# A change to a kernel

A Trainium2 kernel in Tile for eight cores. Each change is traced through the code before it is run; then its result is given, and at the end why.

## The inputs

From the reference program:

~~~python
kernel_name = 'mk_seq_preln_d1_jaxref_r8_647397'
~~~

The reference program's inputs, by name, type and shape, before any split over the cores:

~~~text
L0_attn_x: bfloat16 [1, 2048, 128]
L0_attn_W_in: bfloat16 [2564, 128]
L0_attn_dw_weight: bfloat16 [256, 4]
L0_attn_dw_bias: bfloat16 [256]
L0_attn_W_out: bfloat16 [128, 256]
L0_attn_skip: bfloat16 [256]
L0_attn_dt_bias: bfloat16 [4]
L0_attn_theta_raw: bfloat16 [4, 128]
L0_attn_k_raw: bfloat16 [4, 128]
L0_ffn_router_w: bfloat16 [128, 8]
L0_ffn_router_b: bfloat16 [8]
L0_ffn_sw1: bfloat16 [128, 256]
L0_ffn_sb1: bfloat16 [256]
L0_ffn_sw2: bfloat16 [256, 128]
L0_ffn_sb2: bfloat16 [128]
L0_ffn_rw1: bfloat16 [8, 128, 256]
L0_ffn_rb1: bfloat16 [8, 256]
L0_ffn_rw2: bfloat16 [8, 256, 128]
L0_ffn_rb2: bfloat16 [8, 128]
~~~

## The kernel

This version passes the check below. Parts that the changes do not touch are left out, as marked.

~~~python
import numpy as np
import ml_dtypes
import concourse.bass as bass
from concourse import mybir
BF = mybir.dt.bfloat16
H = mybir.dt.float16
F32 = mybir.dt.float32
AF = mybir.ActivationFunctionType
OP = mybir.AluOpType
HB = 0.2
DT_MIN, DT_MAX = 0.0001, 0.1
K_MAX = 0.5
LN_EPS = 1e-5
L2_EPS = 1e-8
NT = 16
NC = 32
NG = 4
def input_shard_spec():
    hd = ("core_a", "core_b")
    return {
        "L0_attn_dw_weight": (hd, None),
        "L0_attn_dw_bias": (hd,),
        "L0_attn_skip": (hd,),
        "L0_attn_dt_bias": (hd,),
        "L0_attn_theta_raw": (hd, "hbm"),
        "L0_attn_k_raw": (hd, "hbm"),
    }
def _consts():
    t = np.arange(128)
    c2, half, tau = t // 64, (t // 32) % 2, t % 32
    blk = (c2[:, None] == c2[None, :]) & (half[:, None] == half[None, :])
    tri = np.where(half[None, :] == 0, t[:, None] >= t[None, :], t[:, None] <= t[None, :]) & blk
    selr = np.zeros((128, 32))
    selr[t, np.where(half == 1, tau, 31 - tau)] = 1
    selm = np.zeros((128, 2, 2))
    selm[t, half, c2] = 1
    ee = np.zeros((128, 64))
    ee[t, t % 64] = 1
    mask = (c2[:, None] == c2[None, :]) & (t[None, :] >= t[:, None])
    mk16 = (t[:, None] % 32 == np.arange(16)[None, :])
    selc = np.zeros((128, 12))
    selc[32, [0, 2, 5, 6, 8]] = [1, -1, 1, 1, -1]
    selc[0, [1, 3, 4, 7, 9]] = [1, -1, -1, 1, -1]
    cf = np.concatenate([selr, selm.reshape(128, 4), ee, mk16, np.eye(128), selc], 1).astype(np.float32)
    ch = np.concatenate([np.eye(128), mask / 16.0, tri, ee], 1).astype(np.float16)
    cb = np.eye(128).astype(ml_dtypes.bfloat16)
    return cf, ch, cb
def kernel(tc, ins, outs):
    nc = tc.nc
    V, S, P, T = nc.vector, nc.scalar, nc.gpsimd, nc.tensor
# ... lines 51 to 57 left out
    with tc.sbuf_pool(name="sb", bufs=1) as sb, \
            tc.sbuf_pool(name="wk", bufs=2) as wk, \
            tc.tile_pool(name="pmm", bufs=3, space=bass.MemoryType.PSUM) as pmm, \
            tc.tile_pool(name="pe_", bufs=2, space=bass.MemoryType.PSUM) as pe_, \
            tc.tile_pool(name="pz", bufs=2, space=bass.MemoryType.PSUM) as pz, \
            tc.tile_pool(name="po", bufs=1, space=bass.MemoryType.PSUM) as po:
        def mm_tile(shape, dt=F32, nm="mm"):
            return pmm.tile(shape, dt, tag="mm", name=nm)
        def sc_tile(shape, dt=F32, nm="sc"):
            return pe_.tile(shape, dt, tag="e", name=nm)
        def z_tile(shape, dt=F32, nm="z"):
            return pz.tile(shape, dt, tag="z", name=nm)
        def o_tile(shape, dt=F32, nm="o"):
            return po.tile(shape, dt, tag="o", name=nm)
        def tsc(eng, o, a, s1, op0=OP.mult, s2=None, op1=None):
            if s2 is None:
                eng.tensor_scalar(out=o, in0=a, scalar1=s1, scalar2=None, op0=op0)
            else:
                eng.tensor_scalar(out=o, in0=a, scalar1=s1, scalar2=s2, op0=op0, op1=op1)
        def tt(eng, o, a, b, op=OP.mult):
            eng.tensor_tensor(out=o, in0=a, in1=b, op=op)
        def stt(eng, o, a, s, b, op0=OP.mult, op1=OP.add):
            eng.scalar_tensor_tensor(out=o, in0=a, scalar=s, in1=b, op0=op0, op1=op1)
        ms = tc.manual_schedule(engines={mybir.EngineType.PE, mybir.EngineType.Activation, mybir.EngineType.DVE, mybir.EngineType.Pool})
        ms.__enter__()
        W = g["W_in"]
        apid = nc.scalar.partition_id()
        ahead = apid // 2
        wdt = sb.tile([128, 1], BF, name="wdt")
        nc.scalar.dma_start(out=wdt[:], in_=W[bass.ds(512 + ahead, 1), :].rearrange("o d -> d o"))
        S.preload_act_table_set("natural_log_exp_and_others")
        cb = sb.tile([128, 128], BF, name="cb")
        nc.sync.dma_start(out=cb[:], in_=cb_d[:, :])
        idb = cb[:, :]
        xin = sb.tile([128, NT, 128], BF, name="xin")
        xv = g["x"][0].rearrange("(k p) d -> p k d", p=128)
        for q in range(4):
            nc.sync.dma_start(out=xin[:, 4 * q:4 * q + 4, :], in_=xv[:, 4 * q:4 * q + 4, :])
        tk = sb.tile([64, 2, 64], BF, name="tk")
        P.dma_start(out=tk[:, 0, :], in_=g["theta_raw"][0].partition_broadcast(64))
        P.dma_start(out=tk[:, 1, :], in_=g["k_raw"][0].partition_broadcast(64))
        cf = sb.tile([128, 256], F32, name="cf")
        nc.sync.dma_start(out=cf[:], in_=cf_d[:, :])
        dtb = sb.tile([128, 1], BF, name="dtb")
        nc.sync.dma_start(out=dtb[:], in_=g["dt_bias"][:].partition_broadcast(128))
        ch = sb.tile([128, 448], H, name="ch")
        nc.sync.dma_start(out=ch[:], in_=ch_d[:, :])
        selr = cf[:, 0:32]
        selm = cf[:, 32:36].rearrange("p (a b) -> p a b", a=2)
        ee = cf[:, 36:100]
        mk16 = cf[:, 100:116]
        idf = cf[:, 116:244]
        selc = cf[:, 244:256]
        idh = ch[:, 0:128]
        cmask = ch[:, 128:256]
        trih = ch[:, 256:384]
# ... lines 114 to 118 left out
        wxn = sb.tile([64, 128], BF, name="wxn")
        P.dma_start(out=wxn[:], in_=W[bass.ds(256 + head * 64, 64), :])
        wbc = sb.tile([128, 4, 128], BF, name="wbc")
        P.dma_start(out=wbc[:], in_=W[bass.ds(516 + head * 512, 512), :].rearrange("(g n) d -> n g d", n=128))
        dww = sb.tile([64, 4], BF, name="dww")
# ... lines 124 to 127 left out
        wn = sb.tile([64, 4, 128], BF, name="wn")
        for gi in range(4):
            nc.sync.dma_start(out=wn[:, gi, :], in_=W[bass.ds(516 + shead * 512 + snh * 64 + gi * 128, 64), :])
        dwb = sb.tile([1, 64], BF, name="dwb")
        nc.sync.dma_start(out=dwb[:], in_=g["dw_bias"][:].unsqueeze(0))
        skb = sb.tile([128, 64], BF, name="skb")
        nc.sync.dma_start(out=skb[:], in_=g["skip"][:].partition_broadcast(128))
        wzn = sb.tile([128, 2, 128], BF, name="wzn")
        nc.sync.dma_start(out=wzn[:], in_=W[0:256, :].rearrange("(k p) d -> p k d", p=128))
        won = sb.tile([128, 256], BF, name="won")
        nc.sync.dma_start(out=won[:], in_=g["W_out"][:, :])
        ones = sb.tile([128, 128], BF, name="ones")
        V.memset(ones[:], 1.0)
        ebase = sb.tile([128, 8], F32, name="ebase")
        V.memset(ebase[:], float(np.e))
        nhalf = sb.tile([128, 2], F32, name="nhalf")
        V.memset(nhalf[:], -0.5)
        XT = sb.tile([128, 4 + 2048], H, name="XT")
        V.memset(XT[:, 0:4], 0.0)
        E = sb.tile([64, 33, 33], F32, name="E")
        V.memset(E[:], 0.0)
        V.memset(E[:, :, 0:1], 1.0)
        FSf = [sb.tile([128, 8, 68], H, name=f"FSf{i}") for i in range(NG)]
        FSg = [sb.tile([128, 8, 68], H, name=f"FSg{i}") for i in range(NG)]
        for i in range(NG):
            V.memset(FSf[i][:, :, 32:34], 1.0)
            V.memset(FSg[i][:, :, 32:34], 0.0)
        WT = sb.tile([128, 9, 128], H, name="WT")
        FT = sb.tile([128, 33], F32, name="FT")
        GT = sb.tile([128, 33], F32, name="GT")
        V.memset(FT[:, 0:2], 1.0)
        V.memset(GT[:, 0:1], 0.0)
        V.memset(GT[:, 1:2], -HB)
        cc = sb.tile([128, 7], F32, name="cc")
        dt2 = sb.tile([128, 64], F32, name="dt2")
        V.memset(dt2[:], 0.0)
        ek = sb.tile([64, 2, 64], F32, name="ek")
        akr = sb.tile([64, 64], F32, name="akr")
        RR = sb.tile([64, NT, 64], F32, name="RR")
        cps = z_tile([128, 8], F32, "cps")
        dps = z_tile([128, 16], F32, "dps")
        xr = sb.tile([128, 2048], BF, name="xr")
        def raw(q):
            tp = mm_tile([128, 4, 128], BF, "tr")
            for j in range(4):
                T.transpose(tp[:, j, :], xin[:, 4 * q + j, :], idb)
            S.copy(xr[:, 512 * q:512 * q + 512], tp[:].rearrange("p a b -> p (a b)"))
        def dtmm(q):
            for j in range(4):
                k = 4 * q + j
                T.matmul(dps[:, k:k + 1], xr[:, 128 * k:128 * k + 128], wdt[:], start=True, stop=True)
        st = sb.tile([128, NT, 6], F32, name="st")
        mean = sb.tile([128, NT], F32, name="mean")
        rstd = sb.tile([128, NT], F32, name="rstd")
        nmr = sb.tile([128, NT], F32, name="nmr")
        xn = sb.tile([128, NT, 128], H, name="xn")
        nsw = sb.tile([128, 2], F32, name="nsw")
        lna = sb.tile([128, NT], F32, name="lna")
        lnb = sb.tile([128, NT], F32, name="lnb")
        def lnstat(lo, hi):
            sl = slice(lo, hi)
            me, mo = st[:, sl, 1], st[:, sl, 4]
            ve, vo = st[:, sl, 2], st[:, sl, 5]
            tt(V, lna[:, sl], me, mo, OP.subtract)
            tt(V, lnb[:, sl], ve, vo, OP.add)
            stt(V, lna[:, sl], lna[:, sl], 0.25, lna[:, sl], OP.mult, OP.mult)
            tsc(V, lnb[:, sl], lnb[:, sl], 1.0 / 128, OP.mult, LN_EPS, OP.add)
            tt(V, mean[:, sl], me, mo, OP.add)
            tt(V, lnb[:, sl], lnb[:, sl], lna[:, sl], OP.add)
            tsc(V, mean[:, sl], mean[:, sl], 0.5)
            S.activation(lnb[:, sl], lnb[:, sl], AF.Ln)
            S.activation(rstd[:, sl], lnb[:, sl], AF.Exp, scale=-0.5)
        def xn_act(k):
            S.activation(xn[:, k, :], xin[:, k, :], AF.Identity, scale=rstd[:, k:k + 1], bias=nmr[:, k:k + 1])
        def xn_dve(k):
            tsc(V, xn[:, k, :], xin[:, k, :], mean[:, k:k + 1], OP.subtract, rstd[:, k:k + 1], OP.mult)
        def xt_T(q):
            tp = sc_tile([128, 4, 128], H, "tp")
            for j in range(4):
                T.transpose(tp[:, j, :], xn[:, 4 * q + j, :], idh)
            return tp
        def xt_copy(q, tp):
            S.copy(XT[:, 4 + 512 * q:516 + 512 * q], tp[:].rearrange("p a b -> p (a b)"))
        raw(0)
        raw(1)
        S.activation(ek[:], tk[:], AF.Exp, scale=-1.0)
        S.activation(ek[:], ek[:], AF.Ln, bias=1.0)
        for k in range(8):
            V.bn_stats(out=st[:, k, :], in_=xin[:, k, :])
        raw(2)
        S.activation(ek[:], ek[:], AF.Exp, scale=-1.0)
        S.activation(akr[0:32, :], ek[0:32, 1, :], AF.Copy, scale=K_MAX)
        S.activation(akr[32:64, :], ek[32:64, 0, :], AF.Square, scale=float(np.pi))
        for k in range(8, 12):
            V.bn_stats(out=st[:, k, :], in_=xin[:, k, :])
        raw(3)
        lnstat(0, 8)
        for q in range(4):
            dtmm(q)
        for i in range(2):
            T.matmul(cps[64 * i:64 * i + 64, 0:6], akr[:], selc[0:64, 6 * i:6 * i + 6], start=True, stop=True, skip_group_check=True)
        T.matmul(cps[:, 6:7], ones[:], wdt[:], start=True, stop=True, skip_group_check=True)
        for k in range(12, 16):
            V.bn_stats(out=st[:, k, :], in_=xin[:, k, :])
        S.copy(nsw[:, 1:2], dtb[:])
        S.activation(nsw[:, 0:1], cps[:, 6:7], AF.Copy, scale=-1.0)
        lnstat(8, 16)
        S.copy(cc[:, 0:6], cps[:, 0:6])
        tsc(P, cc[64:128, 5:6], cc[64:128, 5:6], 0.0, OP.mult, -1.0, OP.add)
        tt(P, RR[:], akr[:].unsqueeze(1).to_broadcast([64, NT, 64]), mk16[0:64].unsqueeze(2).to_broadcast([64, NT, 64]))
        stt(V, nmr[:], mean[:], -1.0, rstd[:], OP.mult, OP.mult)
        cA, ck, cnA, cnk, ccd, cco = (cc[:, i:i + 1] for i in range(6))
        s1 = sb.tile([128, 2], F32, name="s1")
        t1 = sb.tile([128, 16], F32, name="t1")
        t2 = sb.tile([128, 16], F32, name="t2")
        t3 = sb.tile([128, 16], F32, name="t3")
        t4 = sb.tile([128, 16], F32, name="t4")
        def tables(eng):
            m = 1
            while m <= 16:
                Gm, Fm = GT[:, m:m + 1], FT[:, m:m + 1]
                Fr, Gr = FT[:, 1:m + 1], GT[:, 1:m + 1]
                tsc(eng, s1[:, 0:1], Gm, cnA)
                tsc(eng, s1[:, 1:2], Gm, cnk, OP.mult, Fm, OP.add)
                tsc(eng, t1[:, 0:m], Gr, s1[:, 0:1])
                tsc(eng, t2[:, 0:m], Gr, s1[:, 1:2])
                tsc(eng, t3[:, 0:m], Fr, Fm)
                tsc(eng, t4[:, 0:m], Fr, Gm)
                tt(eng, FT[:, m + 1:2 * m + 1], t3[:, 0:m], t1[:, 0:m], OP.add)
                tt(eng, GT[:, m + 1:2 * m + 1], t4[:, 0:m], t2[:, 0:m], OP.add)
                m *= 2
        wnh = sb.tile([64, 4, 128], H, name="wnh")
        By, Bv, Cy, Cv = (wnh[:, i, :] for i in range(4))
        wxh = sb.tile([64, 128], H, name="wxh")
        dwf = sb.tile([64, 4], F32, name="dwf")
        DG = sb.tile([64, 9, 64], H, name="DG")
        dwbh = sb.tile([1, 64], BF, name="dwbh")
        skh = sb.tile([128, 64], F32, name="skh")
        A64, nA64, nk64 = cc[0:64, 0:1], cc[0:64, 2:3], cc[0:64, 3:4]
        P.tensor_copy(out=dwf[:], in_=dww[:])
        P.tensor_copy(out=wnh[:], in_=wn[:])
        P.tensor_copy(out=wxh[:], in_=wxn[:])
        P.tensor_copy(out=dwbh[:], in_=dwb[:])
        tsc(P, skh[:], skb[:], 0.5)
        tsc(P, cc[:, 6:7], cc[:, 0:1], cnk)
        dA, dnA, dnk, dnkA, dn1 = (DG[:, i, :] for i in range(5))
        terms = [
# ... lines 275 to 284 left out
        WXT = sb.tile([128, 4, 64], H, name="WXT")
        GR = sb.tile([128, 2, 128], H, name="GR")
        dth = sb.tile([128, NT], H, name="dth")
        XDT = sb.tile([128, 2048], H, name="XDT")
        u = sb.tile([128, NT, 64], H, name="u")
        nrm = sb.tile([128, 2, NT], F32, name="nrm")
        scu = sb.tile([128, NT], F32, name="scu")
        sku = sb.tile([128, NT, 64], F32, name="sku")
        U = sb.tile([128, NT, 64], H, name="U")
        LD2 = sb.tile([128, NT, 64], H, name="LD2")
        WZT = sb.tile([128, 256], BF, name="WZT")
        WOT = sb.tile([128, 2, 128], BF, name="WOT")
        XTo = sb.tile([128, 256], H, name="XTo")
        sz = sb.tile([128, 2, 256], H, name="sz")
        b1T = sb.tile([128, 2, 9], F32, name="b1T")
        b1n = sb.tile([9, 256], BF, name="b1n")
        PP = sb.tile([64, 33, 33], H, name="PP")
        PTs = sb.tile([33, NC, 2, 32], H, name="PTs")
        TTT = sb.tile([33, 2, 128], H, name="TTT")
        dtT = sb.tile([64, 128], F32, name="dtT")
        def gram():
            gp = sc_tile([128, 2, 128], F32, "gp")
            for i in range(2):
                for j in range(2):
                    T.matmul(gp[:, i, :], wbc[:, 2 * i + j, :], wbc[:, 2 * i + j, :], start=(j == 0), stop=(j == 1))
            S.copy(GR[:], gp[:])
        dt = sb.tile([128, NT], F32, name="dt")
        stt(V, dt[:], mean[:], nsw[:, 0:1], dps[:])
        xn_dve(0)
        xn_dve(1)
        tt(V, dt[:], dt[:], rstd[:])
        gram()
        xn_dve(2)
        tsc(V, dt[:], dt[:], nsw[:, 1:2], OP.add, 20.0, OP.min)
        S.activation(dt[:], dt[:], AF.Exp)
        S.activation(dt[:], dt[:], AF.Ln, bias=1.0)
        xn_dve(3)
        tp0 = xt_T(0)
# ... lines 323 to 325 left out
        xn_dve(4)
        tsc(V, dt[:], dt[:], DT_MIN, OP.max, DT_MAX, OP.min)
        dl = sb.tile([128, 2, NT, 2], F32, name="dl")
        xn_dve(5)
        for hf in range(2):
            tt(V, dl[:, hf, :, :], dt[:].unsqueeze(2).to_broadcast([128, NT, 2]),
               selm[:, hf, :].unsqueeze(1).to_broadcast([128, NT, 2]))
        dcp = z_tile([64, 32], F32, "dcp")
        T.matmul(dcp[:], dl[:].rearrange("p a b c -> p (a b c)"), selr, start=True, stop=True)
        rho = sb.tile([64, 32], F32, name="rho")
        pf = sb.tile([64, 32], F32, name="pf")
        om = sb.tile([64, 32], F32, name="om")
        for k in range(14, 16):
            xn_act(k)
        V.tensor_copy(out=dth[:], in_=dt[:])
        V.tensor_copy(out=dt2[:, 0:16], in_=dt[:])
        tt(V, dt2[:, 32:48], dt[:], dt[:])
        xn_dve(6)
        tsc(V, om[:], dcp[:], -1.0 / HB, OP.mult, 1.0, OP.add)
        xn_dve(7)
        V.reciprocal(out=rho[:], in_=om[:])
        tp1 = xt_T(1)
        xt_copy(1, tp1)
        V.tensor_tensor_scan(out=pf[:], data0=om[:], data1=om[:], initial=1.0, op0=OP.mult, op1=OP.bypass)
        tsc(V, rho[:], rho[:], -1.0, OP.add)
        tables(P)
        nps = o_tile([128, 2, NT], F32, "nps")
        POOL_EN = (3, 5)
        ens, yps = {}, {}
        pairs = [(q, i) for q in range(4) for i in range(2)]
        def yp_mm(x):
            q, i = pairs[x]
            yp = mm_tile([128, 512], F32, "yp")
            T.matmul(yp[:], GR[:, i, :], XT[:, 4 + 512 * q:516 + 512 * q], start=True, stop=True)
            yps[x] = yp
            if x in POOL_EN:
                yc = wk.tile([128, 512], H, name="yc")
                S.copy(yc[:], yp[:])
                yps[x] = yc
        def en_mul(x):
            q, i = pairs[x]
            en = wk.tile([128, 512], H, name="en", bufs=4)
            tt(P if x in POOL_EN else V, en[:], yps[x][:], XT[:, 4 + 512 * q:516 + 512 * q])
            ens[x] = en
        def en_mm(x):
            q, i = pairs[x]
            for j in range(4):
                k = 4 * q + j
                T.matmul(nps[:, i, k:k + 1], ens[x][:, 128 * j:128 * j + 128], ones[:, 0:1], start=True, stop=True, skip_group_check=True)
        def ld(q):
            ldp = mm_tile([128, 4, 64], F32, "ldp")
            T.matmul(ldp[:], dtT[:], RR[:, 4 * q:4 * q + 4, :], start=True, stop=True)
            S.activation(LD2[:, 4 * q:4 * q + 4, :], ldp[:], AF.Ln, bias=1.0)
        def weights(k0):
            ks = list(range(k0, min(k0 + 4, 9)))
            wp = sc_tile([128, 4, 128], F32, "wp")
            for k in ks:
                for h2 in range(2):
                    ts_ = terms[k][h2]
                    for n, (src, dg) in enumerate(ts_):
                        T.matmul(wp[:, k - k0, 64 * h2:64 * h2 + 64], src, dg, start=(n == 0), stop=(n == len(ts_) - 1), skip_group_check=True)
            if k0 == 0:
                S.copy(WT[:, 0:4, :], wp[:])
            elif k0 == 4:
                S.copy(WT[:, 4:6, :], wp[:, 0:2, :])
                S.copy(WT[:, 6, 64:128], wp[:, 2, 64:128])
                S.copy(WT[:, 7, :], wp[:, 3, :])
            else:
                S.copy(WT[:, 8, 0:64], wp[:, 0, 0:64])
        def xdt(q):
            bc = mm_tile([128, 4, 128], F32, "bc")
            for j in range(4):
                k = 4 * q + j
                T.matmul(bc[:, j, :], dth[:, k:k + 1].to_broadcast([128, 128]), idh, start=True, stop=True)
            return lambda: tt(V, XDT[:, 512 * q:512 * q + 512], bc[:].rearrange("p a b -> p (a b)"), XT[:, 4 + 512 * q:516 + 512 * q])
        def conv(q):
            up = mm_tile([128, 8, 64], F32, "up")
            T.matmul(up[:], ones[0:1, 0:128], dwbh[:].unsqueeze(1).to_broadcast([1, 8, 64]), start=True, stop=False, skip_group_check=True)
            for k in range(8):
                tk0 = 4 + 128 * (8 * q + k)
                for j in range(4):
                    T.matmul(up[:, k, :], XT[:, tk0 - 3 + j:tk0 - 3 + j + 128], WXT[:, j, :], start=False, stop=(j == 3), skip_group_check=True)
            S.activation(u[:, 8 * q:8 * q + 8, :], up[:], AF.Silu)
        def fill():
            tp3 = xt_T(3)
            xt_copy(3, tp3)
            yp_mm(0)
            yp_mm(1)
            xn_dve(8)
            yield
            xn_dve(9)
            V.memset(WT[:, 6, 0:64], 0.0)
            V.memset(WT[:, 8, 64:128], 0.0)
            dtp = z_tile([64, 128], F32, "dtp")
            T.transpose(dtp[:], dt2[:], idf)
            S.copy(dtT[:], dtp[:])
            yield
            xn_dve(10)
            yield
            xn_dve(11)
            tp2 = xt_T(2)
            xt_copy(2, tp2)
            nc.sync.dma_start(out=XTo[:], in_=XT[:, bass.ds(4 + spid * 256, 256)])
            yp_mm(2)
            yield
            en_mul(0)
            yield
            en_mul(1)
            en_mm(0)
            yp_mm(3)
            for j in range(4):
                S.activation(DG[:, 5 + j, :], id64, AF.Copy, scale=dwf[:, j:j + 1])
            yield
            en_mul(2)
            yp_mm(6)
            yield
            en_mul(3)
            en_mul(6)
            en_mm(1)
            yp_mm(7)
            yield
            xp = sc_tile([128, 4, 64], F32, "xp")
            for j in range(4):
                T.matmul(xp[:, j, :], wxh[:], DG[:, 5 + j, :], start=True, stop=True)
            S.copy(WXT[:], xp[:])
            yield
            en_mul(7)
            en_mm(2)
            yp_mm(4)
            yield
            yp_mm(5)
            for i, sc_ in ((0, A64), (1, nA64), (2, nk64), (3, cc[0:64, 6:7])):
                S.activation(DG[:, i, :], id64, AF.Copy, scale=sc_)
            S.activation(DG[:, 4, :], id64, AF.Copy, scale=-1.0)
            yield
            en_mul(4)
            en_mul(5)
            en_mm(6)
            en_mm(3)
            ld(0)
            yield
            ld(1)
            en_mm(7)
            yield
            x0 = xdt(0)
            yield
            x0()
            ld(2)
            yield
            ld(3)
            en_mm(4)
            x1 = xdt(1)
            yield
            x1()
            en_mm(5)
            yield
            x2 = xdt(2)
            tsc(V, nrm[:], nps[:], 0.0, OP.max, L2_EPS, OP.add)
            S.activation(nrm[:], nrm[:], AF.Ln)
            S.activation(nrm[:], nrm[:], AF.Exp, scale=-0.5)
            S.preload_act_table_set("silu_and_others")
            yield
            conv(0)
            yield
            x2()
            zt = sc_tile([128, 4, 128], BF, "zt")
            for i in range(2):
                T.transpose(zt[:, i, :], wzn[:, i, :], idb)
                T.transpose(zt[:, 2 + i, :], won[:, 128 * i:128 * i + 128], idb)
            S.copy(WZT[:], zt[:, 0:2, :].rearrange("p a b -> p (a b)"))
            S.copy(WOT[:], zt[:, 2:4, :])
            yield
            tt(V, scu[:], dt[:], nrm[:, 0, :])
            tsc(V, nrm[:, 1, :], nrm[:, 1, :], 16.0)
            zps = mm_tile([128, 2, 256], F32, "zgp")
            for k in range(2):
                T.matmul(zps[:, k, :], XTo[:, 128 * k:128 * k + 128], WZT[:], start=True, stop=True)
            S.activation(sz[:], zps[:], AF.Silu)
            tt(P, U[:, 0:8], u[:, 0:8], scu[:, 0:8].unsqueeze(2).to_broadcast([128, 8, 64]))
            x3 = xdt(3)
            yield
            conv(1)
            S.preload_act_table_set("natural_log_exp_and_others")
            yield
            x3()
            weights(0)
            yield
            weights(4)
            yield
            weights(8)
            tt(P, U[:, 8:16], u[:, 8:16], scu[:, 8:16].unsqueeze(2).to_broadcast([128, 8, 64]))
            yield
        fl = fill()
        batches = {8: (1, 9), 16: (9, 17), 24: (17, 25), 28: (25, 29), 32: (29, 33)}
        def scale(lo, hi):
            n = hi - lo
            tt(V, PP[:, lo:hi, :], E[:, lo:hi, :], pf[:, lo - 1:hi - 1].unsqueeze(2).to_broadcast([64, n, 33]))
        def emm(lo, hi):
            n = hi - lo
            ept = sc_tile([33, 8, 64], H, "ept")
            for i in range(lo, hi):
                T.transpose(ept[:, i - lo, :], PP[:, i, :], id64)
            S.copy(PTs[:, :, 1, lo - 1:hi - 1], ept[:, 0:n, 32:64].rearrange("p s c -> p c s"))
            S.copy(PTs[:, :, 0, 33 - hi:33 - lo].rearrange("p c s -> p s c")[:, ::-1, :], ept[:, 0:n, 0:32])
        for i in range(1, 33):
            stt(V, E[:, i, 1:i + 1], E[:, i - 1, 0:i], rho[:, i - 1:i], E[:, i - 1, 1:i + 1])
            next(fl, None)
            if i in batches and i != 32:
                scale(*batches[i])
            if i in (10, 18, 26):
                emm(i - 9, i - 1)
        for _ in fl:
            pass
        scale(29, 33)
        ttp = sc_tile([33, 2, 128], F32, "ttp")
        for j, tb in enumerate((FT, GT)):
            T.transpose(ttp[:, j, :], tb[:], idf)
        S.copy(TTT[:], ttp[:])
        emm(25, 33)
        tt(P, sku[:], u[:], skh[:].unsqueeze(1).to_broadcast([128, NT, 64]))
        xown = sb.tile([128, 2, 128], BF, name="xown")
        nc.sync.dma_start(out=xown[:], in_=g["x"][0][bass.ds(spid * 256, 256), :].rearrange("(p two) d -> p two d", two=2))
        w1 = sb.tile([128, 9, 256], BF, name="w1")
        w2 = sb.tile([128, 9, 2, 128], BF, name="w2")
# ... lines 550 to 554 left out
        nc.sync.dma_start(out=b1n[0:8, :], in_=g["f_rb1"][:, :])
        nc.sync.dma_start(out=b1n[8:9, :], in_=g["f_sb1"][:].unsqueeze(0))
        b2 = sb.tile([8, 128], BF, name="b2")
        nc.sync.dma_start(out=b2[:], in_=g["f_rb2"][:, :])
        b2s = sb.tile([1, 128], BF, name="b2s")
        nc.sync.dma_start(out=b2s[:], in_=g["f_sb2"][:].unsqueeze(0))
        rw = sb.tile([128, 8], BF, name="rw")
        nc.sync.dma_start(out=rw[:], in_=g["f_router_w"][:, :])
        rb = sb.tile([1, 8], BF, name="rb")
        nc.sync.dma_start(out=rb[:], in_=g["f_router_b"][:].unsqueeze(0))
        ep = sc_tile([128, 2, 2, 32], F32, "ep")
        for fi in range(2):
            T.matmul(ep[:, fi, 1, :], TTT[:, fi, :], PTs[:, :, 1, 31], start=True, stop=True)
            T.matmul(ep[:, fi, 0, :], TTT[:, fi, :], PTs[:, :, 0, 0], start=True, stop=True)
        ef = sb.tile([128, 2, 2, 32], F32, name="ef")
        V.tensor_copy(out=ef[:], in_=ep[:])
        f1, g1 = ef[:, 0, 1, 0:31], ef[:, 1, 1, 0:31]
        f2, g2 = ef[:, 0, 0, 1:32], ef[:, 1, 0, 1:32]
        t_ = sb.tile([128, 10, 31], F32, name="t_")
        Fp, Gp, m1, m2, m3, m4, de, rd, ro, rr = (t_[:, i, :] for i in range(10))
        SC = sb.tile([128, 31, 2], F32, name="SC")
        PSI = [sb.tile([128, 8, 2, 64], H, name=f"PSI{i}") for i in range(4)]
        def trans():
# ... lines 578 to 601 left out
            yield
        def mkpsi(i, eng):
            n = 8 if i < 3 else 7
            for a in range(2):
                tt(eng, PSI[i][:, 0:n, a, :], eeh.unsqueeze(1).to_broadcast([128, n, 64]),
                   SC[:, 8 * i:8 * i + n, a].unsqueeze(2).to_broadcast([128, n, 64]))
        O = sb.tile([128, NT, 64], H, name="O")
        KTs, QTs, KNs, STs = {}, {}, {}, {}
        def psi(c):
            return PSI[c // 8][:, c % 8, :, :].rearrange("p a b -> p (a b)")
        def prod(gi):
            t0 = 512 * gi
            xs = XT[:, 4 + t0:516 + t0]
            xds = XDT[:, t0:t0 + 512]
            xs4 = xs.rearrange("p (c a t) -> p c a t", c=8, a=2)
            xds4 = xds.rearrange("p (c a t) -> p c a t", c=8, a=2)
            for fi, FS in ((0, FSf[gi]), (1, FSg[gi])):
                fp = mm_tile([128, 8, 2, 32], F32, "fp")
                T.matmul(fp[:].rearrange("p c a t -> p (c a t)"), TTT[:, fi, :],
                         PTs[:, 8 * gi:8 * gi + 8, :, :].rearrange("p c a t -> p (c a t)"), start=True, stop=True)
                S.copy(FS[:].rearrange("p c (a t) -> p c a t", a=2)[:, :, :, 0:32], fp[:])
                yield
            lp = mm_tile([128, 4, 128], F32, "lp")
            for j in range(4):
                k = 4 * gi + j
                for a in range(2):
                    T.matmul(lp[64 * a:64 * a + 64, j, :], LD2[:, k, :], trih, start=True, stop=True, skip_group_check=True)
            IV = wk.tile([128, 8, 2, 32], H, name="IV")
            S.activation(IV[:].rearrange("p c a t -> p (c a t)"), lp[:].rearrange("p a b -> p (a b)"), AF.Exp, scale=-1.0)
            yield
            def view(FS, off):
                return FS[:, :, 0:66].rearrange("p c (a t) -> p c a t", a=2)[:, :, :, off:off + 32]
            KT = wk.tile([128, 8, 2, 32], H, name="KT")
            QT = wk.tile([128, 8, 2, 32], H, name="QT")
            for which, dst, off, ihalf in ((0, KT, 0, 0), (1, QT, 1, 1)):
                pa = mm_tile([128, 8, 2, 32], F32, "pa")
                paf = pa[:].rearrange("p c a t -> p (c a t)")
                pb = mm_tile([128, 8, 2, 32], F32, "pb")
                if which == 0:
                    T.matmul(paf, WT[:, 6, :], xds, start=True, stop=False)
                    T.matmul(paf, WT[:, 0, :], xs, start=False, stop=True)
                    T.matmul(pb[:, :, 0, :], WT[:, 8, :], xds4[:, :, 0, :], start=True, stop=False, skip_group_check=True)
                    T.matmul(pb[:, :, 1, :], WT[:, 7, :], xds4[:, :, 1, :], start=False, stop=False, skip_group_check=True)
                    T.matmul(pb[:, :, 0, :], WT[:, 2, :], xs4[:, :, 0, :], start=False, stop=False, skip_group_check=True)
                    T.matmul(pb[:, :, 1, :], WT[:, 1, :], xs4[:, :, 1, :], start=False, stop=True, skip_group_check=True)
                else:
                    T.matmul(paf, WT[:, 3, :], xs, start=True, stop=True)
                    T.matmul(pb[:, :, 0, :], WT[:, 4, :], xs4[:, :, 0, :], start=True, stop=False, skip_group_check=True)
                    T.matmul(pb[:, :, 1, :], WT[:, 5, :], xs4[:, :, 1, :], start=False, stop=True, skip_group_check=True)
                p1 = wk.tile([128, 8, 2, 32], H, name="p1")
                p2 = wk.tile([128, 8, 2, 32], H, name="p2")
                tt(V, p1[:], pa[:], view(FSf[gi], off))
                yield
                tt(V, p2[:], pb[:], view(FSg[gi], off))
                tt(P, dst[:], p1[:], p2[:], OP.add)
                tt(V, dst[:, :, ihalf, :], dst[:, :, ihalf, :], IV[:, :, ihalf, :])
                yield
            if gi < NG - 1:
                mkpsi(gi + 1, P)
            KTf = KT[:].rearrange("p c a t -> p (c a t)")
            QTf = QT[:].rearrange("p c a t -> p (c a t)")
            kp = pe_.tile([128, 4, 128], F32, tag="e", name="kp")
            KN = wk.tile([128, 4, 128], H, name="KN")
            for j in range(4):
                for c2 in range(2):
                    c = 8 * gi + 2 * j + c2
                    if c < NC - 1:
                        T.matmul(kp[64 * c2:64 * c2 + 64, j, :], KTf[:, 128 * j + 64 * c2:128 * j + 64 * c2 + 64], psi(c), start=True, stop=True, skip_group_check=True)
            if gi < NG - 1:
                S.activation(KN[:], kp[:], AF.Copy, scale=1.0 / 16)
            else:
                S.activation(KN[:, 0:3], kp[:, 0:3], AF.Copy, scale=1.0 / 16)
                S.activation(KN[0:64, 3], kp[0:64, 3], AF.Copy, scale=1.0 / 16)
            yield
            sp = sc_tile([128, 4, 128], F32, "sp")
            for j in range(4):
                T.matmul(sp[:, j, :], KTf[:, 128 * j:128 * j + 128], QTf[:, 128 * j:128 * j + 128], start=True, stop=True)
            ST = wk.tile([128, 4, 128], H, name="ST")
            tt(V, ST[:], sp[:], cmask.unsqueeze(1).to_broadcast([128, 4, 128]))
            QTs[gi], KNs[gi], STs[gi] = QTf, KN, ST
            yield
        zb = {}
        def chain(gi):
            QTf, KN, ST = QTs[gi], KNs[gi], STs[gi]
            for j in range(4):
                k = 4 * gi + j
                for c2 in range(2):
# ... lines 689 to 696 left out
                    zn = wk.tile([128, 64], H, tag="zb", bufs=6, name="zb")
# ... lines 698 to 710 left out
        def weave(*gens):
            gens = list(gens)
            while gens:
                for x in list(gens):
                    try:
                        next(x)
                    except StopIteration:
                        gens.remove(x)
# ... lines 719 to 722 left out
        for gi in range(1, NG):
# ... lines 724 to 731 left out
        REC = sb.tile([128, 8, 2, 64], H, name="REC")
# ... lines 733 to 738 left out
        yz = sb.tile([128, 2, 4, 64], H, name="yz")
        yzf = yz[:].rearrange("p k h c -> p k (h c)")
        yp = sc_tile([128, 2, 2, 128], H, "ytp")
        yT = sb.tile([128, 2, 256], H, name="yT")
# ... lines 743 to 747 left out
        V.tensor_copy(out=yT[:], in_=yp[:].rearrange("p i k t -> p i (k t)"))
        x1 = sb.tile([128, 2, 128], F32, name="x1")
        st2 = sb.tile([128, 2, 6], F32, name="st2")
        mv = sb.tile([128, 2, 2], F32, name="mv")
        rs2 = sb.tile([128, 2], F32, name="rs2")
        xn2 = sb.tile([128, 2, 128], H, name="xn2")
        x2p = sc_tile([128, 2, 128], H, "x2p")
        x2T = sb.tile([128, 256], H, name="x2T")
# ... lines 756 to 769 left out
        V.tensor_copy(out=x2T[:], in_=x2p[:].rearrange("p a b -> p (a b)"))
        h1 = sb.tile([128, 9, 2, 256], H, name="h1")
        order = [8, 0, 1, 2, 3, 4, 5, 6, 7]
        def up_proj(e):
            hp = mm_tile([128, 2, 256], F32, "hp")
            for hh in range(2):
                T.matmul(hp[:, hh, :], w1[:, e, 128 * hh:128 * hh + 128], x2T[:], start=True, stop=True)
            for hh in range(2):
                S.activation(h1[:, e, hh, :], hp[:, hh, :], AF.Gelu, bias=b1T[:, hh, e:e + 1])
        rp = pe_.tile([128, 2, 8], F32, tag="e", name="rp")
# ... lines 780 to 784 left out
        lg = sb.tile([128, 2, 8], F32, name="lg")
        V.tensor_copy(out=lg[:], in_=rp[:])
        top = sb.tile([128, 2, 8], F32, name="top")
        ex = sb.tile([128, 2, 8], F32, name="ex")
        sm = sb.tile([128, 2], F32, name="sm")
        wt = sb.tile([128, 2, 8], F32, name="wt")
        wtb = sb.tile([128, 2, 8], H, name="wtb")
# ... lines 792 to 797 left out
        V.reduce_sum(out=sm[:], in_=ex[:], axis=mybir.AxisListType.X)
        V.reciprocal(out=sm[:], in_=sm[:])
# ... lines 800 to 802 left out
        V.tensor_copy(out=wtb[:], in_=wt[:])
# ... lines 804 to 807 left out
        wtT = sb.tile([8, 256], H, name="wtT")
        V.tensor_copy(out=wtT[:], in_=wtp[:])
        yo = sb.tile([128, 2, 128], BF, name="yo")
        fsh = pe_.tile([128, 2, 128], F32, tag="e", name="fsh")
# ... lines 812 to 829 left out
        EV = sb.tile([128, 8, 256], BF, name="EV")
# ... lines 831 to 839 left out
~~~

## The check

Each version is built for the chip and then run in the instruction-level simulator with its race detector on. The run must end, and the outputs must be finite and agree with the reference within bounds. A version can fail by a data race, a semaphore race, a deadlock, NaN or inf, wrong values, a read of memory that it has not written, or a refusal by the build. The simulator fills memory that was never written with NaN and refuses most reads of bytes that still belong to an earlier tile. Tile gives a tile its slot at its first write; tiles of one tag take their slots in the order in which the code first writes them, while other ready work may be reordered; a deadlock over slots is found when the kernel is built.

## Change 1, to the kernel above

~~~diff
--- before.py
+++ after.py
@@ -37,7 +37,7 @@
     ee = np.zeros((128, 64))
     ee[t, t % 64] = 1
     mask = (c2[:, None] == c2[None, :]) & (t[None, :] >= t[:, None])
-    mk16 = (t[:, None] % 32 == np.arange(16)[None, :])
+    mk16 = (t[:, None] % 16 == np.arange(16)[None, :])
     selc = np.zeros((128, 12))
     selc[32, [0, 2, 5, 6, 8]] = [1, -1, 1, 1, -1]
     selc[0, [1, 3, 4, 7, 9]] = [1, -1, -1, 1, -1]
@@ -93,9 +93,9 @@
         xv = g["x"][0].rearrange("(k p) d -> p k d", p=128)
         for q in range(4):
             nc.sync.dma_start(out=xin[:, 4 * q:4 * q + 4, :], in_=xv[:, 4 * q:4 * q + 4, :])
-        tk = sb.tile([64, 2, 64], BF, name="tk")
-        P.dma_start(out=tk[:, 0, :], in_=g["theta_raw"][0].partition_broadcast(64))
-        P.dma_start(out=tk[:, 1, :], in_=g["k_raw"][0].partition_broadcast(64))
+        tk = sb.tile([128, 2, 64], BF, name="tk")
+        P.dma_start(out=tk[:, 0, :], in_=g["theta_raw"][0].partition_broadcast(128))
+        P.dma_start(out=tk[:, 1, :], in_=g["k_raw"][0].partition_broadcast(128))
         cf = sb.tile([128, 256], F32, name="cf")
         nc.sync.dma_start(out=cf[:], in_=cf_d[:, :])
         dtb = sb.tile([128, 1], BF, name="dtb")
@@ -153,17 +153,19 @@
             V.memset(FSf[i][:, :, 32:34], 1.0)
             V.memset(FSg[i][:, :, 32:34], 0.0)
         WT = sb.tile([128, 9, 128], H, name="WT")
-        FT = sb.tile([128, 33], F32, name="FT")
-        GT = sb.tile([128, 33], F32, name="GT")
-        V.memset(FT[:, 0:2], 1.0)
-        V.memset(GT[:, 0:1], 0.0)
-        V.memset(GT[:, 1:2], -HB)
+        V.memset(WT[:, 6, 0:64], 0.0)
+        V.memset(WT[:, 8, 64:128], 0.0)
+        FG = sb.tile([128, 2, 33], F32, name="FG")
+        V.memset(FG[:, 0, 0:2], 1.0)
+        V.memset(FG[:, 1, 0:1], 0.0)
+        V.memset(FG[:, 1, 1:2], -HB)
         cc = sb.tile([128, 7], F32, name="cc")
-        dt2 = sb.tile([128, 64], F32, name="dt2")
-        V.memset(dt2[:], 0.0)
-        ek = sb.tile([64, 2, 64], F32, name="ek")
-        akr = sb.tile([64, 64], F32, name="akr")
-        RR = sb.tile([64, NT, 64], F32, name="RR")
+        dt2 = sb.tile([128, 2, 4, NT], H, name="dt2")
+        dsq = sb.tile([128, NT], F32, name="dsq")
+        ek = sb.tile([128, 2, 64], F32, name="ek")
+        akr = sb.tile([128, 64], F32, name="akr")
+        akh = sb.tile([128, 64], H, name="akh")
+        RR = sb.tile([128, NT, 64], H, name="RR")
         cps = z_tile([128, 8], F32, "cps")
         dps = z_tile([128, 16], F32, "dps")
         xr = sb.tile([128, 2048], BF, name="xr")
@@ -216,8 +218,11 @@
             V.bn_stats(out=st[:, k, :], in_=xin[:, k, :])
         raw(2)
         S.activation(ek[:], ek[:], AF.Exp, scale=-1.0)
-        S.activation(akr[0:32, :], ek[0:32, 1, :], AF.Copy, scale=K_MAX)
-        S.activation(akr[32:64, :], ek[32:64, 0, :], AF.Square, scale=float(np.pi))
+        for o in (0, 64):
+            S.activation(akr[o:o + 32, :], ek[o:o + 32, 1, :], AF.Copy, scale=K_MAX)
+            S.activation(akr[o + 32:o + 64, :], ek[o + 32:o + 64, 0, :], AF.Square, scale=float(np.pi))
+        P.tensor_copy(out=akh[:], in_=akr[:])
+        tt(P, akh[64:128, :], akr[64:128, :], akh[64:128, :], OP.subtract)
         for k in range(8, 12):
             V.bn_stats(out=st[:, k, :], in_=xin[:, k, :])
         raw(3)
@@ -225,7 +230,7 @@
         for q in range(4):
             dtmm(q)
         for i in range(2):
-            T.matmul(cps[64 * i:64 * i + 64, 0:6], akr[:], selc[0:64, 6 * i:6 * i + 6], start=True, stop=True, skip_group_check=True)
+            T.matmul(cps[64 * i:64 * i + 64, 0:6], akr[0:64, :], selc[0:64, 6 * i:6 * i + 6], start=True, stop=True, skip_group_check=True)
         T.matmul(cps[:, 6:7], ones[:], wdt[:], start=True, stop=True, skip_group_check=True)
         for k in range(12, 16):
             V.bn_stats(out=st[:, k, :], in_=xin[:, k, :])
@@ -233,28 +238,21 @@
         S.activation(nsw[:, 0:1], cps[:, 6:7], AF.Copy, scale=-1.0)
         lnstat(8, 16)
         S.copy(cc[:, 0:6], cps[:, 0:6])
+        tt(P, RR[:], akh[:].unsqueeze(1).to_broadcast([128, NT, 64]), mk16.unsqueeze(2).to_broadcast([128, NT, 64]))
         tsc(P, cc[64:128, 5:6], cc[64:128, 5:6], 0.0, OP.mult, -1.0, OP.add)
-        tt(P, RR[:], akr[:].unsqueeze(1).to_broadcast([64, NT, 64]), mk16[0:64].unsqueeze(2).to_broadcast([64, NT, 64]))
         stt(V, nmr[:], mean[:], -1.0, rstd[:], OP.mult, OP.mult)
         cA, ck, cnA, cnk, ccd, cco = (cc[:, i:i + 1] for i in range(6))
-        s1 = sb.tile([128, 2], F32, name="s1")
-        t1 = sb.tile([128, 16], F32, name="t1")
-        t2 = sb.tile([128, 16], F32, name="t2")
-        t3 = sb.tile([128, 16], F32, name="t3")
-        t4 = sb.tile([128, 16], F32, name="t4")
+        tS = sb.tile([128, 2, 2], F32, name="tS")
+        tP = sb.tile([128, 2, 2, 16], F32, name="tP")
         def tables(eng):
             m = 1
             while m <= 16:
-                Gm, Fm = GT[:, m:m + 1], FT[:, m:m + 1]
-                Fr, Gr = FT[:, 1:m + 1], GT[:, 1:m + 1]
-                tsc(eng, s1[:, 0:1], Gm, cnA)
-                tsc(eng, s1[:, 1:2], Gm, cnk, OP.mult, Fm, OP.add)
-                tsc(eng, t1[:, 0:m], Gr, s1[:, 0:1])
-                tsc(eng, t2[:, 0:m], Gr, s1[:, 1:2])
-                tsc(eng, t3[:, 0:m], Fr, Fm)
-                tsc(eng, t4[:, 0:m], Fr, Gm)
-                tt(eng, FT[:, m + 1:2 * m + 1], t3[:, 0:m], t1[:, 0:m], OP.add)
-                tt(eng, GT[:, m + 1:2 * m + 1], t4[:, 0:m], t2[:, 0:m], OP.add)
+                eng.tensor_copy(out=tS[:, :, 0], in_=FG[:, :, m])
+                tsc(eng, tS[:, 0, 1:2], FG[:, 1, m:m + 1], cnA)
+                tsc(eng, tS[:, 1, 1:2], FG[:, 1, m:m + 1], cnk, OP.mult, FG[:, 0, m:m + 1], OP.add)
+                tt(eng, tP[:, :, :, 0:m], FG[:, :, 1:m + 1].unsqueeze(1).to_broadcast([128, 2, 2, m]),
+                   tS[:].unsqueeze(3).to_broadcast([128, 2, 2, m]))
+                tt(eng, FG[:, :, m + 1:2 * m + 1], tP[:, :, 0, 0:m], tP[:, :, 1, 0:m], OP.add)
                 m *= 2
         wnh = sb.tile([64, 4, 128], H, name="wnh")
         By, Bv, Cy, Cv = (wnh[:, i, :] for i in range(4))
@@ -301,7 +299,7 @@
         PP = sb.tile([64, 33, 33], H, name="PP")
         PTs = sb.tile([33, NC, 2, 32], H, name="PTs")
         TTT = sb.tile([33, 2, 128], H, name="TTT")
-        dtT = sb.tile([64, 128], F32, name="dtT")
+        dtT = sb.tile([128, 128], H, name="dtT")
         def gram():
             gp = sc_tile([128, 2, 128], F32, "gp")
             for i in range(2):
@@ -338,8 +336,9 @@
         for k in range(14, 16):
             xn_act(k)
         V.tensor_copy(out=dth[:], in_=dt[:])
-        V.tensor_copy(out=dt2[:, 0:16], in_=dt[:])
-        tt(V, dt2[:, 32:48], dt[:], dt[:])
+        tt(V, dsq[:], dt[:], dt[:])
+        V.tensor_copy(out=dt2[:, 0, 0, :], in_=dt[:])
+        V.tensor_copy(out=dt2[:, 0, 2, :], in_=dsq[:])
         xn_dve(6)
         tsc(V, om[:], dcp[:], -1.0 / HB, OP.mult, 1.0, OP.add)
         xn_dve(7)
@@ -348,9 +347,11 @@
         xt_copy(1, tp1)
         V.tensor_tensor_scan(out=pf[:], data0=om[:], data1=om[:], initial=1.0, op0=OP.mult, op1=OP.bypass)
         tsc(V, rho[:], rho[:], -1.0, OP.add)
+        tt(V, dt2[:, 0, 1, :], dt[:], dt2[:, 0, 0, :], OP.subtract)
+        tt(V, dt2[:, 0, 3, :], dsq[:], dt2[:, 0, 2, :], OP.subtract)
         tables(P)
         nps = o_tile([128, 2, NT], F32, "nps")
-        POOL_EN = (3, 5)
+        POOL_EN = (5,)
         ens, yps = {}, {}
         pairs = [(q, i) for q in range(4) for i in range(2)]
         def yp_mm(x):
@@ -414,13 +415,9 @@
             xn_dve(8)
             yield
             xn_dve(9)
-            V.memset(WT[:, 6, 0:64], 0.0)
-            V.memset(WT[:, 8, 64:128], 0.0)
-            dtp = z_tile([64, 128], F32, "dtp")
-            T.transpose(dtp[:], dt2[:], idf)
-            S.copy(dtT[:], dtp[:])
             yield
             xn_dve(10)
+            dtp = None
             yield
             xn_dve(11)
             tp2 = xt_T(2)
@@ -429,65 +426,69 @@
             yp_mm(2)
             yield
             en_mul(0)
+            V.tensor_copy(out=dt2[:, 1], in_=dt2[:, 0])
+            dtp = z_tile([128, 128], H, "dtp")
+            T.transpose(dtp[:], dt2[:].rearrange("p a b k -> p (a b k)"), idh)
+            S.copy(dtT[:], dtp[:])
             yield
             en_mul(1)
+            yp_mm(3)
             en_mm(0)
-            yp_mm(3)
             for j in range(4):
                 S.activation(DG[:, 5 + j, :], id64, AF.Copy, scale=dwf[:, j:j + 1])
             yield
             en_mul(2)
             yp_mm(6)
+            en_mm(1)
             yield
             en_mul(3)
+            yp_mm(7)
+            en_mm(2)
+            yield
             en_mul(6)
-            en_mm(1)
-            yp_mm(7)
-            yield
+            yp_mm(4)
+            en_mm(3)
             xp = sc_tile([128, 4, 64], F32, "xp")
             for j in range(4):
                 T.matmul(xp[:, j, :], wxh[:], DG[:, 5 + j, :], start=True, stop=True)
             S.copy(WXT[:], xp[:])
             yield
             en_mul(7)
-            en_mm(2)
-            yp_mm(4)
-            yield
             yp_mm(5)
+            en_mm(6)
+            yield
+            en_mul(4)
+            x0 = xdt(0)
+            en_mm(7)
             for i, sc_ in ((0, A64), (1, nA64), (2, nk64), (3, cc[0:64, 6:7])):
                 S.activation(DG[:, i, :], id64, AF.Copy, scale=sc_)
             S.activation(DG[:, 4, :], id64, AF.Copy, scale=-1.0)
             yield
-            en_mul(4)
             en_mul(5)
-            en_mm(6)
-            en_mm(3)
+            x1 = xdt(1)
+            en_mm(4)
+            yield
+            x0()
             ld(0)
-            yield
+            en_mm(5)
+            yield
+            x1()
+            x2 = xdt(2)
             ld(1)
-            en_mm(7)
-            yield
-            x0 = xdt(0)
-            yield
-            x0()
-            ld(2)
-            yield
-            ld(3)
-            en_mm(4)
-            x1 = xdt(1)
-            yield
-            x1()
-            en_mm(5)
-            yield
-            x2 = xdt(2)
+            yield
             tsc(V, nrm[:], nps[:], 0.0, OP.max, L2_EPS, OP.add)
             S.activation(nrm[:], nrm[:], AF.Ln)
             S.activation(nrm[:], nrm[:], AF.Exp, scale=-0.5)
+            x2()
+            x3 = xdt(3)
+            ld(2)
+            yield
+            ld(3)
+            x3()
             S.preload_act_table_set("silu_and_others")
             yield
             conv(0)
             yield
-            x2()
             zt = sc_tile([128, 4, 128], BF, "zt")
             for i in range(2):
                 T.transpose(zt[:, i, :], wzn[:, i, :], idb)
@@ -497,22 +498,25 @@
             yield
             tt(V, scu[:], dt[:], nrm[:, 0, :])
             tsc(V, nrm[:, 1, :], nrm[:, 1, :], 16.0)
+            tt(P, U[:, 0:8], u[:, 0:8], scu[:, 0:8].unsqueeze(2).to_broadcast([128, 8, 64]))
+            yield
             zps = mm_tile([128, 2, 256], F32, "zgp")
             for k in range(2):
                 T.matmul(zps[:, k, :], XTo[:, 128 * k:128 * k + 128], WZT[:], start=True, stop=True)
             S.activation(sz[:], zps[:], AF.Silu)
-            tt(P, U[:, 0:8], u[:, 0:8], scu[:, 0:8].unsqueeze(2).to_broadcast([128, 8, 64]))
-            x3 = xdt(3)
             yield
             conv(1)
             S.preload_act_table_set("natural_log_exp_and_others")
             yield
-            x3()
             weights(0)
             yield
             weights(4)
-            yield
             weights(8)
+            yield
+            ttp = sc_tile([33, 2, 128], F32, "ttp")
+            for j in range(2):
+                T.transpose(ttp[:, j, :], FG[:, j, :], idf)
+            S.copy(TTT[:], ttp[:])
             tt(P, U[:, 8:16], u[:, 8:16], scu[:, 8:16].unsqueeze(2).to_broadcast([128, 8, 64]))
             yield
         fl = fill()
@@ -537,10 +541,6 @@
         for _ in fl:
             pass
         scale(29, 33)
-        ttp = sc_tile([33, 2, 128], F32, "ttp")
-        for j, tb in enumerate((FT, GT)):
-            T.transpose(ttp[:, j, :], tb[:], idf)
-        S.copy(TTT[:], ttp[:])
         emm(25, 33)
         tt(P, sku[:], u[:], skh[:].unsqueeze(1).to_broadcast([128, NT, 64]))
         xown = sb.tile([128, 2, 128], BF, name="xown")
@@ -633,7 +633,8 @@
                 return FS[:, :, 0:66].rearrange("p c (a t) -> p c a t", a=2)[:, :, :, off:off + 32]
             KT = wk.tile([128, 8, 2, 32], H, name="KT")
             QT = wk.tile([128, 8, 2, 32], H, name="QT")
-            for which, dst, off, ihalf in ((0, KT, 0, 0), (1, QT, 1, 1)):
+            eng = V if gi == 0 else P
+            for which, dst, off in ((0, KT, 0), (1, QT, 1)):
                 pa = mm_tile([128, 8, 2, 32], F32, "pa")
                 paf = pa[:].rearrange("p c a t -> p (c a t)")
                 pb = mm_tile([128, 8, 2, 32], F32, "pb")
@@ -653,9 +654,14 @@
                 tt(V, p1[:], pa[:], view(FSf[gi], off))
                 yield
                 tt(V, p2[:], pb[:], view(FSg[gi], off))
-                tt(P, dst[:], p1[:], p2[:], OP.add)
-                tt(V, dst[:, :, ihalf, :], dst[:, :, ihalf, :], IV[:, :, ihalf, :])
+                tt(eng, dst[:], p1[:], p2[:], OP.add)
+                if gi == 0:
+                    tt(V, dst[:, :, which, :], dst[:, :, which, :], IV[:, :, which, :])
                 yield
+            if gi > 0:
+                tt(V, KT[:, :, 0, :], KT[:, :, 0, :], IV[:, :, 0, :])
+                yield
+                tt(V, QT[:, :, 1, :], QT[:, :, 1, :], IV[:, :, 1, :])
             if gi < NG - 1:
                 mkpsi(gi + 1, P)
             KTf = KT[:].rearrange("p c a t -> p (c a t)")
~~~

### Trace

1. The diff by hunk.
- `mk16` takes `% 16`, so each 16-row block repeats the 16x16 identity.
- `tk`, `ek`, `akr` grow to 128 partitions; `akh` (fp16) and `dsq` are new; `RR`, `dtT`, `dt2` become fp16.
- `FT`/`GT` merge into `FG[128,2,33]`; `tS`, `tP` replace `s1`, `t1`..`t4`; the `WT` memsets move earlier.
- The `cps` matmul reads `akr[0:64]`; `RR` moves ahead of the `cc[64:128,5:6]` write.
- `POOL_EN` loses 3; `fill()` is reordered over tags "mm", "e", "z", "en"; `ttp` moves into it.
- `prod` picks `eng` by `gi` and moves the `IV` products later for `gi > 0`.

2. Row mapping of the split product. `dt2[:].rearrange("p a b k -> p (a b k)")` has column 64a+16b+k. After the transpose, rows 0-15 of `dtT` hold dt high, 16-31 dt low, 32-47 dsq high, 48-63 dsq low, and 64-127 repeat them. `akr` rows 0-31 hold k, 32-63 theta squared, with the same at 64 and 96. `akh[64:128]` becomes `akr - akh`, the low part. Row p of `RR` is `akh[p]` where p%16 == k. Summed over 128 rows this gives (dt hi + dt lo)(k hi + k lo) plus the same for dsq and theta squared. The old product was dt times k on rows 0-15 and dt squared times theta squared on rows 32-47. The values agree. Old rows 16-31 were masked off by `% 32`; now they carry the low part, as needed.

3. Does fp16 lose too much? dt lies in [1e-4, 0.1]. The residuals fall into fp16 subnormals with a spacing near 6e-8, and dsq near 1e-8 may round to zero. Multiplied by at most about 10, the absolute error is below 1e-6 beside the `bias=1.0` of the Ln. It is too small to matter.

4. Is every byte of `dt2` and `RR` written first? `dt2[:,0,0]` and `[:,0,2]` come from copies, `[:,0,1]` and `[:,0,3]` from the subtracts before `tables(P)`, and `dt2[:,1]` from the copy just ahead of `T.transpose(dtp...)`. The removed memset covered gaps that no longer exist. `akh` is written whole by `P.tensor_copy`, then its upper half is rewritten with all operands on partitions 64-127, so each Q7 core reads only its own partitions. Both copies of `akr` are written by the loop `for o in (0, 64)`, starting at partitions 0, 32, 64, 96. `tk` is now broadcast to 128 rows. The `selc` rows 0 and 32 still lie within `akr[0:64]`.

5. The transpose types: `dtp` is fp16, the input `dt2` fp16, the identity `idh` fp16, the same type combination as `xt_T`. `ld` multiplies fp16 by fp16 with K=128 into fp32 `[128,4,64]`, which is 1 KiB, within a bank. Pool operands are `akh`, `akr`, `mk16`, `RR`, all SBUF; mixed fp32/fp16 input also occurs in `tt(P, U..., u..., scu...)`.

6. `tables`. tS[0,0]=Fm, tS[1,0]=Gm, tS[0,1]=Gm·cnA, tS[1,1]=Gm·cnk+Fm. tP[x,y,r]=FG[y,r+1]·tS[x,y]. The sum over y gives F·Fm+G·s1_0 for x=0, and F·Gm+G·s1_1 for x=1, which match t3+t1 and t4+t2.
For m=1, column 2 is written; for m=4, columns 5-8; for m=16, columns 17-32, the last being 32 of 33. Patterns have three free dims, and the Trainium skill's vector-operand page gives `tensor_tensor` three 3-D patterns; `view(FSf[gi], off)` has three free dims as well. Nothing in the arithmetic or the shapes breaks.

7. "mm" slots, three of them. Order: yp0, yp1, yp2, yp3, yp6, yp7, yp4, yp5, bc0, bc1, ldp0, bc2, ldp1, bc3, ldp2, ldp3, up0, zgp, up1. For each it is enough that the reader of the tile three earlier stands earlier in the code.
- yp3 needs `en_mul(0)`, one step before. yp6 needs `en_mul(1)`, yp7 `en_mul(2)`, yp4 `en_mul(3)`, yp5 `en_mul(6)`: all earlier.
- For bc0 it is `en_mul(7)`; for bc1 `en_mul(4)`; for ldp0 the `S.copy(yc...)` of yp5.
- For bc2 it is `x0()`, for ldp1 `x1()`, both issued ahead. For bc3 it is the Ln of ldp0; for ldp2 `x2()`, in the same step before `ld(2)`; for ldp3 the Ln of ldp1.
- For up0 it is `x3()`, written after `ld(3)` but before `conv(0)`. For zgp and up1 it is the Ln of ldp2 and ldp3.
No writer precedes the reader that frees its slot.

8. "en" has four slots: order 0,1,2,3,6,7,4,5. en6 needs `en_mm(0)`, issued in the `en_mul(1)` step; en7 needs `en_mm(1)`; en4 needs `en_mm(2)`; en5 needs `en_mm(3)`, in the `en_mul(6)` step. All eight `en_mm` precede the read of `nps`, the last being `en_mm(5)` two steps before. With x=3 off Pool, `en_mul(3)` reads PSUM on VectorE, which is allowed; x=5 still reads the SBUF copy `yc`.

9. "z": `dtp` follows cps, dps, dcp, whose readers (`nsw`/`cc`, the first `dt` line, `om`) are earlier. "e": `xp`, `zt`, three `wp`, `ttp` and each `ept` are copied out before the next yield, so two slots suffice when `emm` falls between. `TTT` is written in the 24th step, before `ep`; `FG` was finished by Pool in `tables(P)`.

10. Tables on ScalarE: Ln of `nrm` and of `ld(2)`, `ld(3)` all stand before `preload_act_table_set("silu_and_others")`; Silu for `conv(0)`, `sz`, `conv(1)` before the return preload. `U[:, 0:8]` follows `conv(0)` and `scu`; `zps` follows the `WZT` copy. `weights(0)` follows the `DG` writes, and the early `WT` memsets touch regions that the S copies skip.

11. `prod`: `which` equals the old `ihalf` (0 for KT, 1 for QT). For `gi > 0` both products follow the Pool adds and precede the `kp` and `sp` matmuls that read KT and QT. One yield is added; does it alter `weave`? The printed `weave` drains generators of any length. `chain` and `trans` are partly left out; no printed line there names `FT`, `GT` or `s1`.

12. No fault stands on the printed lines. The riskiest new access is the "mm" slot reuse around `xdt`/`ld`, closed by `x1()` standing before `ld(1)` and `x2()` before `ld(2)`; next is the a/b/k row mapping, closed in step 2. A pass is forecast.

Verdict before the run: it passes the check (chance of passing: 88 in 100).

### Result

The version passed the check.

## Why change 1 passed

A near version read memory that it had not written, or went out of bounds:

~~~text
concourse.bass_interp.WorkerFailure: Worker process crashed during simulation: 1 (exit code 1), 2 (exit code 1), 3 (exit code 1), 4 (exit code 1), 5 (exit code 1), 6 (exit code 1), 7 (exit code 1), 8 (exit code 1)
Worker 1 raised RuntimeError: Attempt to read data for sbuf tensor WT_185 (id: 34) accessed memory that's partially uninitialized
(The other workers' errors are in this exception's `raised`, and on stderr.)
~~~

From that version to this one:

~~~diff
--- before.py
+++ after.py
@@ -154,4 +154,6 @@
             V.memset(FSg[i][:, :, 32:34], 0.0)
         WT = sb.tile([128, 9, 128], H, name="WT")
+        V.memset(WT[:, 6, 0:64], 0.0)
+        V.memset(WT[:, 8, 64:128], 0.0)
         FG = sb.tile([128, 2, 33], F32, name="FG")
         V.memset(FG[:, 0, 0:2], 1.0)
~~~

The easiest place to break is the zero half-blocks of `WT`. Of block 6, `weights(4)` writes only one half, by `S.copy(WT[:, 6, 64:128], ...)`; of block 8, `weights(8)` writes only one half, by `S.copy(WT[:, 8, 0:64], ...)`. Yet `prod` reads both blocks whole: `T.matmul(paf, WT[:, 6, :], xds, ...)` and `T.matmul(pb[:, :, 0, :], WT[:, 8, :], ...)`. So columns 0-63 of block 6 and 64-127 of block 8 get their data only from the memsets.

The change deletes both memsets from `fill()` and writes them again right after `WT = sb.tile(...)`. `WT` is one tile of a `bufs=1` pool, its memset regions are disjoint from every `S.copy` region, and the memsets come before all readers in program order.

The near version lacks exactly those two lines. Its message names the tile: `WT_185 ... accessed memory that's partially uninitialized`. It names no instruction; the block 6 or block 8 matmuls in `prod` are the likely readers. The deciding rule is the check's: a matmul's read of bytes never written is refused.

The other large risk, slot reuse, also holds: for "mm", `x1()` stands before `ld(1)` and `x2()` before `ld(2)`; for "en", `en_mm(3)` stands in the `en_mul(6)` step, before `en_mul(5)`.

The trace in hindsight. The forecast was right. Step 10 closed the decisive place in half a sentence, "the early `WT` memsets touch regions that the S copies skip", without naming the whole-block reads; step 12 ranked slot reuse above it.

Step 4 is false: "so each Q7 core reads only its own partitions". Cores count from the operand's start, so the subtract on `akh[64:128, :]` gives partitions 64-79 to core 0, while core 4 wrote them in `P.tensor_copy`; the `RR` product swaps back. The passing version has this. The Trainium skill's GPSIMD page requires a wait on the producer's semaphore there; no printed line shows whether Tile emits one (not run on a chip).

Step 11 rests partly on left-out lines of `chain` and `trans`. The build and the simulated result settle the slot order and fp16 split.

To carry over. When memsets move or are deleted beside partial copies into a tile, list the regions the copies skip and check that a surviving write covers each before a whole-block read. For Pool instructions with different start partitions, recount which core owns each partition.
